# A change to a kernel

A Trainium2 kernel in Tile for eight cores. Each change is traced through the code before it is run; then its result is given, and at the end why.

## The inputs

From the reference program:

~~~python
kernel_name = 'mk_flamingo_gated_d1_seqx_r4_0554d2'
~~~

The reference program's inputs, by name, type and shape, before any split over the cores:

~~~text
x: bfloat16 [8, 256, 256]
ctx_768: bfloat16 [8, 120, 192]
g_xattn: bfloat16 [1]
g_ffn: bfloat16 [1]
L0_xattn_Wq: bfloat16 [256, 512]
L0_xattn_Wk: bfloat16 [192, 512]
L0_xattn_Wv: bfloat16 [192, 512]
L0_xattn_Wout: bfloat16 [512, 256]
L0_xattn_bout: bfloat16 [256]
L0_ffn_gate_w: bfloat16 [256, 8]
L0_ffn_w_gate: bfloat16 [8, 256, 512]
L0_ffn_w_up: bfloat16 [8, 256, 512]
L0_ffn_w_down: bfloat16 [8, 512, 256]
L0_ffn_ws_gate: bfloat16 [256, 512]
L0_ffn_ws_up: bfloat16 [256, 512]
L0_ffn_ws_down: bfloat16 [512, 256]
~~~

## The kernel

This version passes the check below.

~~~python
import concourse.bass as bass
from concourse import mybir
from concourse.libnrt import PhysicalAddress, get_dma_mask_from_physical, logical_to_physical_core_id
from concourse.masks import make_identity
F32 = mybir.dt.float32
BF16 = mybir.dt.bfloat16
ACT = mybir.ActivationFunctionType
ALU = mybir.AluOpType
AX = mybir.AxisListType
HEADS = 8
NCTX = 120
LN_EPS = 1e-5
TOPK_EPS = 1e-20
CAP = 128
def input_shard_spec():
    cores = ("core_a", "core_b", "hbm")
    return {"x": (cores, None, None), "ctx_768": (cores, None, None)}
def kernel(tc, ins, outs):
    nc = tc.nc
    out = outs[0]
    x = ins["x"]
    ctx = ins["ctx_768"]
    from contextlib import ExitStack
    with ExitStack() as es:
        cp = es.enter_context(tc.sbuf_pool(name="const", bufs=1))
        wp = es.enter_context(tc.sbuf_pool(name="work", bufs=1))
        hp = es.enter_context(tc.sbuf_pool(name="hid", bufs=6))
        pp = es.enter_context(tc.psum_pool(name="ps", bufs=6))
        rp = es.enter_context(tc.sbuf_pool(name="rest", bufs=1))
        yp = es.enter_context(tc.psum_pool(name="yps", bufs=1))
        def bank(dt=F32):
            n = 512 if dt == F32 else 1024
            return pp.tile([128, n], dt, name="bank", tag="bank")
        xs = cp.tile([128, 2, 256], BF16, name="xs")
        nc.sync.dma_start(out=xs[:], in_=x[0].rearrange("(p t) h -> p t h", t=2))
        cs = cp.tile([NCTX, 192], BF16, name="cs")
        nc.scalar.dma_start(out=cs[:], in_=ctx[0])
        wk = cp.tile([96, 2, 512], BF16, name="wk")
        nc.sync.dma_start(out=wk[:], in_=ins["L0_xattn_Wk"].rearrange("(p c) n -> p c n", c=2))
        wq = cp.tile([128, 2, 512], BF16, name="wq")
        nc.scalar.dma_start(out=wq[:], in_=ins["L0_xattn_Wq"].rearrange("(p c) n -> p c n", c=2))
        nc.scalar.preload_act_table_set("natural_log_exp_and_others")
        wo = cp.tile([128, 4, 256], BF16, name="wo")
        nc.sync.dma_start(out=wo[:], in_=ins["L0_xattn_Wout"].rearrange("(k p) n -> p k n", p=128))
        gx = cp.tile([128, 2], BF16, name="gx")
        nc.sync.dma_start(out=gx[:, 0:1], in_=ins["g_xattn"][:].partition_broadcast(128))
        nc.sync.dma_start(out=gx[:, 1:2], in_=ins["g_ffn"][:].partition_broadcast(128))
        wv = cp.tile([96, 2, 512], BF16, name="wv")
        nc.sync.dma_start(out=wv[:], in_=ins["L0_xattn_Wv"].rearrange("(p c) n -> p c n", c=2))
        gw = cp.tile([128, 2, 8], BF16, name="gw")
        nc.sync.dma_start(out=gw[:], in_=ins["L0_ffn_gate_w"].rearrange("(p c) e -> p c e", c=2))
        WG, WU, WD = [None] * 9, [None] * 9, [None] * 9
        def shared_in(dst, src, c, n, name):
            dst[0] = cp.tile([128, c, n], BF16, name=name)
            return dst[0], ins[src].rearrange("(p c) n -> p c n", c=c)
        def experts_in(dst, src, c, n, lo, hi):
            tile = cp.tile([128, hi - lo, c, n], BF16, name=f"{src}{lo}")
            for e in range(lo, hi):
                dst[e + 1] = tile[:, e - lo]
            nc.sync.dma_start(out=tile[:], in_=ins[src][lo:hi].rearrange("e (p c) n -> p e c n", c=c))
        for dst, src in ((WG, "L0_ffn_ws_gate"), (WU, "L0_ffn_ws_up")):
            t_, i_ = shared_in(dst, src, 2, 512, src)
            nc.sync.dma_start(out=t_[:], in_=i_)
        bo = cp.tile([1, 256], BF16, name="bo")
        nc.sync.dma_start(out=bo[:], in_=ins["L0_xattn_bout"][:].unsqueeze(0))
        boT = cp.tile([128, 2], BF16, name="boT")
        nc.sync.dma_start(out=boT[:], in_=ins["L0_xattn_bout"].rearrange("(p c) -> p c", c=2))
        experts_in(WG, "L0_ffn_w_gate", 2, 512, 0, 4)
        experts_in(WU, "L0_ffn_w_up", 2, 512, 0, 4)
        experts_in(WD, "L0_ffn_w_down", 4, 256, 0, 4)
        for lo in (4, 6):
            experts_in(WG, "L0_ffn_w_gate", 2, 512, lo, lo + 2)
            experts_in(WU, "L0_ffn_w_up", 2, 512, lo, lo + 2)
        td, di = shared_in(WD, "L0_ffn_ws_down", 4, 256, "wd0")
        nc.sync.dma_start(out=td[:, 0:2], in_=di[:, 0:2])
        experts_in(WD, "L0_ffn_w_down", 4, 256, 4, 6)
        experts_in(WD, "L0_ffn_w_down", 4, 256, 6, 8)
        nc.sync.dma_start(out=td[:, 2:4], in_=di[:, 2:4])
        order = es.enter_context(ExitStack())
        order.enter_context(
            tc.manual_schedule(
                engines={mybir.EngineType.PE, mybir.EngineType.Activation, mybir.EngineType.DVE, mybir.EngineType.Pool}
            )
        )
        ident = cp.tile([128, 128], BF16, name="ident")
        make_identity(nc, ident[:])
        ones = cp.tile([128, 128], BF16, name="ones")
        nc.vector.memset(ones[:], 1.0)
        eps = cp.tile([128, 1], F32, name="eps")
        nc.vector.memset(eps[:], LN_EPS)
        kbd = cp.tile([128, 4, 2, NCTX], BF16, name="kbd")
        nc.vector.memset(kbd[:], 0.0)
        vx = cp.tile([NCTX, 8, 65], BF16, name="vx")
        nc.vector.memset(vx[:, :, 64:65], 1.0)
        upper = cp.tile([128, 128], BF16, name="upper")
        nc.gpsimd.memset(upper[:], 1.0)
        nc.gpsimd.affine_select(
            out=upper[:], in_=upper[:], compare_op=ALU.is_gt, fill=0.0, base=0, pattern=[[1, 128]], channel_multiplier=-1
        )
        ioti = cp.tile([128, 256], mybir.dt.int32, name="ioti")
        nc.gpsimd.iota(ioti[:], pattern=[[1, 256]], base=1, channel_multiplier=0)
        iot = cp.tile([128, 256], BF16, name="iot")
        nc.gpsimd.tensor_copy(iot[:], ioti[:])
        every = cp.tile([128, 7, 2, 256], BF16, name="every")
        nc.gpsimd.memset(every[:], 0.0)
        ioth = cp.tile([128, 512], mybir.dt.float16, name="ioth")
        nc.gpsimd.iota(ioth[:], pattern=[[1, 512]], base=1, channel_multiplier=0, allow_small_or_imprecise_dtypes=True)
        yoP = cp.tile([128, 2, 640], BF16, name="yoP")
        nc.gpsimd.memset(yoP[:], 0.0)
        ones8 = cp.tile([128, 8], F32, name="ones8")
        nc.gpsimd.memset(ones8[:], 1.0)
        offx = wp.tile([128, 9], F32, name="offx")
        nc.gpsimd.memset(offx[:], 0.0)
        spare = yp.tile([128, 512], F32, name="spare", tag="yb0")
        def warm(n):
            for _ in range(n):
                nc.tensor.matmul(spare[:, 0:128], ones[:], ones[:], start=True, stop=True, skip_group_check=True)
        warm(19)
        st1 = wp.tile([128, 2, 6], F32, name="st1")
        mv1 = wp.tile([128, 2, 2], F32, name="mv1")
        rs1 = wp.tile([128, 2], F32, name="rs1")
        xn = wp.tile([128, 2, 256], BF16, name="xn")
        for t in range(2):
            nc.vector.bn_stats(out=st1[:, t, :], in_=xs[:, t, :])
            nc.vector.bn_aggr(out=mv1[:, t, :], in_=st1[:, t, :])
            nc.scalar.activation(rs1[:, t : t + 1], mv1[:, t, 1:2], ACT.Ln, bias=eps[:])
            nc.scalar.activation(rs1[:, t : t + 1], rs1[:, t : t + 1], ACT.Exp, scale=-0.5)
        pxr = bank(BF16)[:, 0:512].rearrange("p (c n) -> p c n", c=2)
        for t in range(2):
            for c in range(2):
                nc.tensor.transpose(pxr[:, c, t * 128 : (t + 1) * 128], xs[:, t, c::2], ident[:])
        pc = bank(BF16)
        pcv = pc[:96, 0:240].rearrange("p (c n) -> p c n", c=2)
        for c in range(2):
            nc.tensor.transpose(pcv[:, c, :], cs[:, c::2], ident[:NCTX, :NCTX])
        cT = cp.tile([96, 2, NCTX], BF16, name="cT")
        nc.vector.tensor_copy(cT[:], pcv)
        def normalize(t):
            nc.vector.tensor_scalar(
                xn[:, t, :], xs[:, t, :], mv1[:, t, 0:1], rs1[:, t : t + 1], ALU.subtract, ALU.mult
            )
        normalize(0)
        xsT = wp.tile([128, 2, 256], BF16, name="xsT")
        nc.vector.tensor_copy(xsT[:, 0, :], pxr[:, 0, :])
        nc.scalar.copy(xsT[:, 1, :], pxr[:, 1, :])
        normalize(1)
        tgc = wp.tile([128, 2], F32, name="tgc")
        tg2 = cp.tile([128, 2], F32, name="tg2")
        tgb = cp.tile([128, 256], BF16, name="tgb")
        nc.gpsimd.memset(tgb[:], 0.0)
        tgbT = wp.tile([128, 2], BF16, name="tgbT")
        warm(3)
        pks = [bank(), bank()]
        def keys(m):
            pkv = pks[m // 2][:, 0:240].rearrange("p (m n) -> p m n", m=2)
            for c in range(2):
                nc.tensor.matmul(pkv[:, m % 2, :], wk[:, c, m * 128 : (m + 1) * 128], cT[:, c, :], start=(c == 0), stop=(c == 1))
        def kcopy_half(m2, a, eng):
            pkv = pks[m2][:, 0:240].rearrange("p (m n) -> p m n", m=2)
            eng(kbd[64 * a : 64 * a + 64, 2 * m2 : 2 * m2 + 2, a, :], pkv[64 * a : 64 * a + 64])
        xT = wp.tile([128, 2, 256], BF16, name="xT")
        def x_t(t):
            ps = bank(BF16)
            for c in range(2):
                nc.tensor.transpose(ps[:, c * 128 : (c + 1) * 128], xn[:, t, c::2], ident[:])
            nc.vector.tensor_copy(xT[:, :, t * 128 : (t + 1) * 128], ps[:, 0:256].rearrange("p (c n) -> p c n", c=2))
        keys(0)
        keys(1)
        kcopy_half(0, 0, nc.scalar.copy)
        kcopy_half(0, 1, nc.scalar.copy)
        x_t(0)
        keys(2)
        keys(3)
        nc.vector.tensor_scalar(tgc[:], gx[:], 30.0, -30.0, ALU.min, ALU.max)
        nc.scalar.activation(tgc[:], tgc[:], ACT.Exp, scale=2.0)
        x_t(1)
        kcopy_half(1, 0, nc.scalar.copy)
        kcopy_half(1, 1, nc.vector.tensor_copy)
        nc.vector.tensor_scalar(tgc[:], tgc[:], 1.0, None, ALU.add)
        nc.vector.reciprocal(tgc[:], tgc[:])
        nc.vector.tensor_scalar(tg2[:], tgc[:], -2.0, 1.0, ALU.mult, ALU.add)
        qT = wp.tile([128, 4, 256], BF16, name="qT")
        def queries(t):
            ps = bank()
            for k in range(4):
                for c in range(2):
                    nc.tensor.matmul(
                        ps[:, k * 128 : (k + 1) * 128], wq[:, c, k * 128 : (k + 1) * 128], xT[:, c, t * 128 : (t + 1) * 128],
                        start=(c == 0), stop=(c == 1),
                    )
            return ps
        def query_copy(t, ps):
            for g in range(2):
                nc.scalar.mul(
                    qT[:, 2 * g : 2 * g + 2, t * 128 : (t + 1) * 128],
                    ps[:, g * 256 : (g + 1) * 256].rearrange("p (m n) -> p m n", m=2), 0.125,
                )
        woT = wp.tile([128, 2, 512], BF16, name="woT")
        wot = yp.tile([128, 1024], BF16, name="wot", tag="yb1")[:].rearrange("p (c n) -> p c n", c=2)
        def wout_t(c):
            for k in range(4):
                nc.tensor.transpose(wot[:, c, k * 128 : (k + 1) * 128], wo[:, k, c::2], ident[:])
            nc.scalar.copy(woT[:, c, :], wot[:, c, :])
        pq0 = queries(0)
        query_copy(0, pq0)
        pq1 = queries(1)
        negm = wp.tile([128, 2, 8], BF16, name="negm")
        eT = wp.tile([NCTX, 2, 8, 128], BF16, name="eT")
        att = wp.tile([128, 2, 512], BF16, name="att")
        rsum = wp.tile([128, 2, 8], F32, name="rsum")
        aT = wp.tile([128, 2, 4, 128], BF16, name="aT")
        pst, pav, pat = {}, {}, {}
        def maxes(t, g):
            psim = bank()
            for pr in range(2):
                k = g * 2 + pr
                nc.tensor.matmul(
                    psim[:, pr * 240 : (pr + 1) * 240], qT[:, k, t * 128 : (t + 1) * 128],
                    kbd[:, k].rearrange("p a n -> p (a n)"), start=True, stop=True,
                )
            nc.vector.tensor_reduce(
                out=negm[:, t, g * 4 : g * 4 + 4], in_=psim[:, 0:480].rearrange("p (h n) -> p h n", h=4),
                axis=AX.X, op=ALU.max, negate=True,
            )
        def sims(t, g):
            pst[t, g] = bank()
            for j in range(4):
                k, a = g * 2 + j // 2, j % 2
                nc.tensor.matmul(
                    pst[t, g][:NCTX, j * 128 : (j + 1) * 128], kbd[:, k, a, :], qT[:, k, t * 128 : (t + 1) * 128],
                    start=(j == 0), stop=False, skip_group_check=True,
                )
        def exps(t, g):
            for j in range(4):
                h = g * 4 + j
                nc.tensor.matmul(
                    pst[t, g][:NCTX, j * 128 : (j + 1) * 128], negm[:, t, h : h + 1].to_broadcast([128, NCTX]), ident[:],
                    start=False, stop=(j == 3), skip_group_check=True,
                )
            nc.scalar.activation(
                eT[:, t, g * 4 : g * 4 + 4, :], pst[t, g][:NCTX, :].rearrange("p (h n) -> p h n", h=4), ACT.Exp
            )
        def av(t, g):
            pav[t, g] = bank()
            for j in range(4):
                h = g * 4 + j
                nc.tensor.matmul(pav[t, g][:, j * 65 : (j + 1) * 65], eT[:, t, h, :], vx[:, h, :], start=True, stop=True)
        def norm(t, g):
            v = pav[t, g][:, 0:260].rearrange("p (h d) -> p h d", h=4)
            r = rsum[:, t, g * 4 : g * 4 + 4]
            nc.vector.reciprocal(r, v[:, :, 64])
            nc.vector.tensor_tensor(
                att[:, t, g * 256 : (g + 1) * 256].rearrange("p (h d) -> p h d", h=4),
                v[:, :, 0:64], r.unsqueeze(2).to_broadcast([128, 4, 64]), ALU.mult,
            )
        def att_t(t, g):
            pat[t, g] = bank(BF16)
            for k in range(2):
                kk = 2 * g + k
                nc.tensor.transpose(pat[t, g][:, k * 128 : (k + 1) * 128], att[:, t, kk * 128 : (kk + 1) * 128], ident[:])
        def att_copy(t, g, eng):
            eng(aT[:, t, 2 * g : 2 * g + 2, :], pat[t, g][:, 0:256].rearrange("p (k n) -> p k n", k=2))
        def wout(t, g):
            for k in range(2 * g, 2 * g + 2):
                nc.tensor.matmul(
                    po[t][:, 0:256], aT[:, t, k, :], wo[:, k, :], start=False, stop=(k == 3), skip_group_check=True
                )
        gws = wp.tile([128, 2, 8], F32, name="gws")
        gwc = wp.tile([128, 2, 2, 8], BF16, name="gwc")
        wps = wp.tile([128, 4, 8], F32, name="wps")
        wpr = wp.tile([128, 4, 2, 8], BF16, name="wpr")
        def high_low(dst, src, eng):
            eng.tensor_copy(dst[:, :, 0, :], src)
            eng.tensor_tensor(dst[:, :, 1, :], src, dst[:, :, 0, :], ALU.subtract)
        def flat(v):
            return v.rearrange("p a e -> p (a e)")
        def centre():
            ps = bank()
            for c in range(2):
                nc.tensor.matmul(ps[:, 0:8], ones[:], gw[:, c, :], start=(c == 0), stop=(c == 1))
            nc.vector.scalar_tensor_tensor(
                gws[:], ps[:, 0:8].unsqueeze(1).to_broadcast([128, 2, 8]), -1.0 / 256.0, gw[:], ALU.mult, ALU.add
            )
            high_low(gwc, gws[:], nc.gpsimd)
        lg = {}
        def wprime():
            ps = bank()[:, 0:64].rearrange("p (k n) -> p k n", k=4)
            for k in range(4):
                for c in range(2):
                    nc.tensor.matmul(
                        ps[:, k, :], woT[:, c, k * 128 : (k + 1) * 128], flat(gwc[:, c]), start=(c == 0), stop=(c == 1)
                    )
            nc.vector.tensor_reduce(
                out=wps[:], in_=ps.rearrange("p k (a e) -> p k e a", a=2), axis=AX.X, op=ALU.add
            )
            high_low(wpr, wps[:], nc.vector)
        def logits_x():
            lg["ps"] = bank()[:, 0:32].rearrange("p (t n) -> p t n", t=2)
            for c in range(2):
                nc.tensor.matmul(
                    lg["ps"], tgbT[:, c : c + 1].to_broadcast([128, 128]),
                    flat(gwc[:, c]).unsqueeze(1).to_broadcast([128, 2, 16]), start=(c == 0), stop=False, skip_group_check=True,
                )
            for t in range(2):
                for c in range(2):
                    nc.tensor.matmul(
                        lg["ps"][:, t, :], xsT[:, c, t * 128 : (t + 1) * 128], flat(gwc[:, c]),
                        start=False, stop=False, skip_group_check=True,
                    )
        def logits_a(t, g):
            for k in range(2 * g, 2 * g + 2):
                nc.tensor.matmul(
                    lg["ps"][:, t, :], aT[:, t, k, :], flat(wpr[:, k]), start=False, stop=(k == 3), skip_group_check=True
                )
        def residual(dst, t, start):
            nc.tensor.matmul(dst, ident[:], xs[:, t, :], start=start, stop=False, skip_group_check=True)
            nc.tensor.matmul(dst, ones[:], tgb[:], start=False, stop=False, skip_group_check=True)
        maxes(0, 0)
        query_copy(1, pq1)
        maxes(0, 1)
        wout_t(0)
        pv = bank()
        for c in range(2):
            nc.tensor.matmul(pv[:NCTX, :], cT[:, c, :], wv[:, c, :], start=(c == 0), stop=(c == 1))
        nc.scalar.activation(
            vx[:, :, 0:64], pv[:NCTX, :].rearrange("p (h d) -> p h d", h=8), ACT.Copy, scale=tg2[:NCTX, 0:1]
        )
        nc.gpsimd.tensor_scalar(tgb[0:1, :], bo[:], tg2[0:1, 0:1], None, ALU.mult)
        nc.gpsimd.tensor_scalar(tgbT[:], boT[:], tg2[:, 0:1], None, ALU.mult)
        wus = cp.tile([128, 2, 512], BF16, name="wus")
        nc.gpsimd.tensor_scalar(wus[:], WU[0][:], tg2[:, 1:2], 1.0, ALU.mult, ALU.mult)
        maxes(1, 0)
        sims(0, 0)
        exps(0, 0)
        maxes(1, 1)
        sims(0, 1)
        exps(0, 1)
        sims(1, 0)
        exps(1, 0)
        sims(1, 1)
        av(0, 0)
        exps(1, 1)
        av(0, 1)
        norm(0, 0)
        wout_t(1)
        po = [yp.tile([128, 512], F32, name=f"po{t}", tag=f"yb{t}") for t in range(2)]
        centre()
        norm(0, 1)
        av(1, 0)
        att_t(0, 0)
        residual(po[0][:, 0:256], 0, True)
        att_copy(0, 0, nc.scalar.copy)
        norm(1, 0)
        att_t(0, 1)
        att_copy(0, 1, nc.scalar.copy)
        av(1, 1)
        norm(1, 1)
        wprime()
        wout(0, 0)
        att_t(1, 0)
        att_copy(1, 0, nc.scalar.copy)
        wout(0, 1)
        logits_x()
        residual(po[1][:, 0:256], 1, True)
        att_t(1, 1)
        att_copy(1, 1, nc.scalar.copy)
        logits_a(0, 0)
        logits_a(0, 1)
        wout(1, 0)
        logits_a(1, 0)
        logits_a(1, 1)
        wout(1, 1)
        x2 = wp.tile([128, 2, 256], BF16, name="x2")
        st2 = wp.tile([128, 2, 6], F32, name="st2")
        mv2 = wp.tile([128, 2, 2], F32, name="mv2")
        rs2 = wp.tile([128, 2], F32, name="rs2")
        hrs = wp.tile([128, 2], F32, name="hrs")
        nmr = wp.tile([128, 2], F32, name="nmr")
        x2T = wp.tile([128, 2, 256], BF16, name="x2T")
        def stats2(t):
            nc.vector.bn_stats(out=st2[:, t, :], in_=po[t][:, 0:256])
            nc.vector.bn_aggr(out=mv2[:, t, :], in_=st2[:, t, :])
        def rstd2(t):
            nc.scalar.activation(rs2[:, t : t + 1], mv2[:, t, 1:2], ACT.Ln, bias=eps[:])
            nc.scalar.activation(rs2[:, t : t + 1], rs2[:, t : t + 1], ACT.Exp, scale=-0.5)
        def transposed(src, t, dst, eng):
            ps = bank(BF16)
            for c in range(2):
                nc.tensor.transpose(ps[:, c * 128 : (c + 1) * 128], src[:, t, c::2], ident[:])
            eng(dst[:, :, t * 128 : (t + 1) * 128], ps[:, 0:256].rearrange("p (c n) -> p c n", c=2))
        y = bank()[:].rearrange("p (t n) -> p t n", t=2)
        def again(t, steps):
            terms = [(ident[:], xs[:, t, :]), (ones[:], tgb[:])] + [(aT[:, t, k, :], wo[:, k, :]) for k in range(4)]
            for i in steps:
                nc.tensor.matmul(
                    y[:, t, :], *terms[i], start=(t == 0 and i == 0), stop=False, skip_group_check=True
                )
        def negmean(t):
            nc.vector.scalar_tensor_tensor(nmr[:, t : t + 1], mv2[:, t, 0:1], -1.0, rs2[:, t : t + 1], ALU.mult, ALU.mult)
        def second_norm(t):
            nc.scalar.activation(
                x2[:, t, :], po[t][:, 0:256], ACT.Identity, bias=nmr[:, t : t + 1], scale=rs2[:, t : t + 1]
            )
        lgs = wp.tile([128, 2, 8], F32, name="lgs")
        mx = wp.tile([128, 2, 8], F32, name="mx")
        mr = wp.tile([128, 2, 8], F32, name="mr")
        mask = wp.tile([128, 2, 8], BF16, name="mask")
        again(0, range(6))
        stats2(0)
        rstd2(0)
        nc.vector.tensor_reduce(out=lgs[:], in_=lg["ps"].rearrange("p t (a e) -> p t e a", a=2), axis=AX.X, op=ALU.add)
        negmean(0)
        second_norm(0)
        for t in range(2):
            nc.vector.max(out=mx[:, t, :], in_=lgs[:, t, :])
        stats2(1)
        rstd2(1)
        nc.vector.memset(mx[:, :, 2:8], 3.0e38)
        for t in range(2):
            nc.vector.match_replace(out=mr[:, t, :], in_to_replace=mx[:, t, :], in_values=lgs[:, t, :], imm_value=-3.0e38)
        nc.vector.tensor_tensor(mask[:], mr[:], lgs[:], ALU.not_equal)
        nc.vector.tensor_scalar(x2[:, 1, :], po[1][:, 0:256], mv2[:, 1, 0:1], rs2[:, 1:2], ALU.subtract, ALU.mult)
        junk = wp.tile([128, 1], F32, name="junk")
        nc.scalar.activation(junk[:], rs2[:, 1:2], ACT.Silu)
        dl = wp.tile([128, 2, 8], F32, name="dl")
        ppos = bank()
        pposv = ppos[:, 0:16].rearrange("p (t e) -> p t e", t=2)
        nc.tensor.matmul(pposv[:, 0, :], upper[:], mask[:, 0, :], start=True, stop=True)
        nc.tensor.matmul(pposv[:, 1, :], ones[:], mask[:, 0, :], start=True, stop=False)
        nc.tensor.matmul(pposv[:, 1, :], upper[:], mask[:, 1, :], start=False, stop=True)
        for t in range(2):
            nc.tensor.matmul(ppos[:, 32:40], ones[:], mask[:, t, :], start=(t == 0), stop=(t == 1))
        again(1, range(2))
        slot = wp.tile([128, 2, 8], F32, name="slot")
        nc.vector.scalar_tensor_tensor(slot[:], pposv, 1.0, mask[:], ALU.add, ALU.mult)
        cnt = wp.tile([1, 8], mybir.dt.int32, name="cnt")
        tot = wp.tile([1, 9], mybir.dt.int32, name="tot")
        G = cp.tile([128, 8, 2, CAP], BF16, name="G")
        def onehot(e):
            for t in range(2):
                nc.vector.tensor_scalar(G[:, e, t, :], iot[:, 0:CAP], slot[:, t, e : e + 1], None, ALU.is_equal)
        def onehot_pool(e):
            for t in range(2):
                nc.gpsimd.tensor_scalar(G[:, e, t, :], iot[:, 0:CAP], slot[:, t, e : e + 1], None, ALU.is_equal)
        onehot(0)
        nc.vector.tensor_scalar(cnt[:], ppos[0:1, 32:40], float(CAP), 1.0, ALU.min, ALU.max)
        transposed(x2, 0, x2T, nc.vector.tensor_copy)
        nc.vector.tensor_tensor(dl[:], lgs[:], mx[:, :, 0:1].to_broadcast([128, 2, 8]), ALU.subtract)
        nc.vector.scalar_tensor_tensor(
            dl[:], dl[:], 0.5, rs2[:].unsqueeze(2).to_broadcast([128, 2, 8]), ALU.mult, ALU.mult
        )
        transposed(x2, 1, x2T, nc.scalar.copy)
        for e in range(2, 8):
            onehot_pool(e)
        onehot(1)
        nc.vector.tensor_copy(tot[:, 0:8], ppos[0:1, 32:40])
        nc.vector.tensor_tensor_scan(offx[:, 1:9], ones8[:], ppos[:, 32:40], 0.0, ALU.mult, ALU.add)
        oint = wp.tile([1, 8], mybir.dt.int32, name="oint")
        nc.vector.tensor_copy(oint[:], offx[0:1, 0:8])
        nc.vector.tensor_reduce(out=tot[:, 8:9], in_=ppos[0:1, 32:40], axis=AX.X, op=ALU.max)
        xgp = bank()
        gbank, ubank = [bank(), bank()], [bank(), bank()]
        sp = yp.tile([128, 512], F32, name="sp", tag="yb0")
        yop = yp.tile([128, 512], F32, name="yop", tag="yb1")
        sgs, hids = {}, {}
        def activate(key, b):
            sgs[key] = hp.tile([128, 512], BF16, name="sg", tag="sg")
            nc.scalar.activation(sgs[key][:], gbank[b][:], ACT.Silu)
        def product(key, b):
            hids[key] = hp.tile([128, 512], BF16, name="hd", tag="hd")
            nc.vector.tensor_tensor(hids[key][:], ubank[b][:], sgs[key][:], ALU.mult)
        def shared_mm(half, ps, w):
            for j in range(2):
                for c in range(2):
                    nc.tensor.matmul(
                        ps[:, j * 256 : (j + 1) * 256], w[:, c, half * 2 + j :: 4], x2T[:, c, :], start=(c == 0), stop=(c == 1)
                    )
        xgs = {}
        def load_widths():
            _, ns = nc.values_load_multi_w_load_instructions(
                cnt[0:1, 0:8], engines=[mybir.EngineType.PE], min_val=1, max_val=CAP,
                skip_runtime_bounds_check_because="cnt is clamped to 1 .. CAP when it is written",
            )
            regs = [nc.tensor.shape_register(e) for e in range(8)]
            for e in range(0, 8, 4):
                nc.tensor.move_shape(regs[e : e + 4], [[(1, n)] for n in ns[e : e + 4]])
            return regs
        def gather(e, dynamic=True):
            for c in range(2):
                for t in range(2):
                    o, r = xgp[:, c * CAP : (c + 1) * CAP], G[:, e, t, :]
                    if dynamic:
                        o, r = o.shape_from_register(widths[e]), r.shape_from_register(widths[e])
                    nc.tensor.matmul(o, x2[:, t, c::2], r, start=(t == 0), stop=(t == 1), skip_group_check=True)
            xgs[e] = hp.tile([128, 2, CAP], BF16, name="xg", tag="xg")
            nc.scalar.copy(xgs[e][:], xgp[:, 0 : 2 * CAP].rearrange("p (c n) -> p c n", c=2))
        th = wp.tile([128, 2, 8], F32, name="th")
        pd = wp.tile([128, 2, 8], F32, name="pd")
        pe_ = wp.tile([128, 2, 8], F32, name="pe")
        pm = wp.tile([128, 2, 8], F32, name="pm")
        ss = wp.tile([128, 2, 2], F32, name="ss")
        den = wp.tile([128, 2], F32, name="den")
        rd = wp.tile([128, 2], F32, name="rd")
        wt = wp.tile([128, 2, 8], F32, name="wt")
        def weights():
            nc.vector.tensor_scalar(pd[:], th[:], -1.0, 1.0, ALU.mult, ALU.add)
            nc.vector.reciprocal(pd[:], pd[:])
            nc.vector.scalar_tensor_tensor(pe_[:], th[:], 1.0, pd[:], ALU.add, ALU.mult)
            nc.vector.tensor_tensor(pm[:], pe_[:], mask[:], ALU.mult)
            nc.vector.tensor_reduce(out=ss[:, 0, :], in_=pe_[:], axis=AX.X, op=ALU.add)
            nc.vector.tensor_reduce(out=ss[:, 1, :], in_=pm[:], axis=AX.X, op=ALU.add)
            nc.vector.scalar_tensor_tensor(den[:], ss[:, 0, :], TOPK_EPS, ss[:, 1, :], ALU.mult, ALU.add)
            nc.vector.reciprocal(rd[:], den[:])
            nc.vector.scalar_tensor_tensor(
                wt[:], pm[:], tg2[:, 1:2], rd[:].unsqueeze(2).to_broadcast([128, 2, 8]), ALU.mult, ALU.mult
            )
        mk = wp.tile([128, 2, 8], F32, name="mk")
        psl = wp.tile([128, 2, 8], F32, name="psl")
        smx = wp.tile([128, 2, 8], F32, name="smx")
        wab = wp.tile([128, 2, 2], F32, name="wab")
        scr = wp.tile([128, 8], F32, name="scr")
        sg2 = wp.tile([128, 2, 2, 512], BF16, name="sg2")
        sgw = wp.tile([128, 2, 512], BF16, name="sgw")
        ssb = wp.tile([128, 4, 256], BF16, name="ssb")
        def packed_slots():
            nc.vector.scalar_tensor_tensor(mk[:], slot[:], float(CAP), mask[:], ALU.is_le, ALU.mult)
            nc.vector.tensor_tensor(psl[:], slot[:], offx[:, 0:8].unsqueeze(1).to_broadcast([128, 2, 8]), ALU.add)
            nc.vector.tensor_tensor(psl[:], psl[:], mk[:], ALU.mult)
            for t in range(2):
                nc.vector.max(out=smx[:, t, :], in_=psl[:, t, :])
            for t in range(2):
                for j in range(2):
                    nc.vector.scalar_tensor_tensor(
                        scr[:], psl[:, t, :], smx[:, t, j : j + 1], wt[:, t, :], ALU.is_equal, ALU.mult,
                        accum_out=wab[:, t, j : j + 1],
                    )
        def scatter_rows(t):
            for j in range(2):
                nc.vector.tensor_scalar(
                    sg2[:, t, j, :], ioth[:], smx[:, t, j : j + 1], wab[:, t, j : j + 1], ALU.is_equal, ALU.mult
                )
            nc.gpsimd.tensor_tensor(sgw[:, t, :], sg2[:, t, 0, :], sg2[:, t, 1, :], ALU.add)
        def scatter_weights():
            v = xgp[:].bitcast(BF16).rearrange("p (q n) -> p q n", q=4)
            for q in range(4):
                for t in range(2):
                    nc.tensor.transpose(v[:, q, t * 128 : (t + 1) * 128], sgw[:, t, q * 128 : (q + 1) * 128], ident[:])
            nc.vector.tensor_copy(ssb[:], v)
        def shared_down(half):
            hd = hids[f"s{half}"]
            for j in range(2):
                m = half * 2 + j
                for t in range(2):
                    nc.tensor.matmul(
                        y[:, t, :], hd[:, j * 256 + t * 128 : j * 256 + (t + 1) * 128], WD[0][:, m, :],
                        start=False, stop=False, skip_group_check=True,
                    )
        def bank_of(e):
            return e % 2
        def gate_up(e):
            b = bank_of(e)
            for ps, w in ((gbank[b], WG[e + 1]), (ubank[b], WU[e + 1])):
                for m in range(4):
                    for c in range(2):
                        nc.tensor.matmul(
                            ps[:, m * CAP : (m + 1) * CAP].shape_from_register(widths[e]), w[:, c, m::4],
                            xgs[e][:, c, :].shape_from_register(widths[e]),
                            start=(c == 0), stop=(c == 1), skip_group_check=True,
                        )
            activate(e, b)
        def down(e):
            o = yot[e % 2][:, 0 : 2 * CAP].rearrange("p (c n) -> p c n", c=2)
            for c in range(2):
                for m in range(4):
                    d, r = o[:, c, :], hids[e][:, m * CAP : (m + 1) * CAP]
                    if e >= 2:
                        d, r = d.shape_from_register(widths[e]), r.shape_from_register(widths[e])
                    nc.tensor.matmul(
                        d, WD[e + 1][:, m, c * 128 : (c + 1) * 128], r, start=(m == 0), stop=(m == 3), skip_group_check=True
                    )
            if e == 0:
                _, offs[:] = nc.values_load_multi_w_load_instructions(
                    oint[0:1, 0:8], engines=[mybir.EngineType.Activation], min_val=0, max_val=512,
                    skip_runtime_bounds_check_because="sums of counts, 512 in all",
                )
            nc.scalar.copy(yoP[:, :, bass.ds(offs[e], CAP)], o)
        offs = []
        yot = [sp, yop]
        yos = wp.tile([128, 4, 256], BF16, name="yos")
        def turn(q):
            ps = [gbank[0], ubank[0], gbank[1], ubank[1]][q][:].bitcast(BF16)
            for c in range(2):
                nc.tensor.transpose(ps[:, c * 128 : (c + 1) * 128], yoP[:, c, q * 128 : (q + 1) * 128], ident[:])
            (nc.scalar.copy if q % 2 == 0 else nc.vector.tensor_copy)(yos[:, q, :], ps[:, 0:256])
        def scatter(q):
            for t in range(2):
                nc.tensor.matmul(
                    y[:, t, :], ssb[:, q, t * 128 : (t + 1) * 128], yos[:, q, :], start=False, stop=(q == 3), skip_group_check=True
                )
        trio = [mybir.EngineType.PE, mybir.EngineType.Activation, mybir.EngineType.DVE]
        bounded = "counts of 256 tokens"
        gather(0, dynamic=False)
        nc.scalar.activation(th[:], dl[:], ACT.Tanh)
        shared_mm(0, gbank[0], WG[0])
        activate("s0", 0)
        shared_mm(0, ubank[0], wus)
        widths = load_widths()
        gather(1)
        shared_mm(1, gbank[1], WG[0])
        activate("s1", 1)
        shared_mm(1, ubank[1], wus)
        product("s0", 0)
        weights()
        gate_up(0)
        product("s1", 1)
        packed_slots()
        product(0, 0)
        for i in range(1, 8):
            if i + 1 < 8:
                gather(i + 1)
            gate_up(i)
            if i == 7:
                product(6, 0)
            if i in (1, 2):
                again(1, range(2 * i, 2 * i + 2))
            if i == 6:
                most = nc.values_load(
                    tot[0:1, 8:9], engines=trio, min_val=0, max_val=256, skip_runtime_bounds_check_because=bounded
                )
            if i < 6:
                product(i, i % 2)
            if i in (1, 2):
                scatter_rows(i - 1)
            if i >= 2:
                down(i - 2)
            if i == 6:
                scatter_weights()
        down(6)
        product(7, 1)
        shared_down(0)
        shared_down(1)
        down(7)
        for q in range(4):
            turn(q)
        for q in range(4):
            scatter(q)
        def rest(e):
            g2 = rp.tile([128, 2, 128], BF16, name="g2", tag="g2")
            for t in range(2):
                nc.vector.tensor_scalar(g2[:, t, :], iot[:, CAP : CAP + 128], slot[:, t, e : e + 1], None, ALU.is_equal)
            for c in range(2):
                for t in range(2):
                    nc.tensor.matmul(xgp[:, c * 128 : (c + 1) * 128], x2[:, t, c::2], g2[:, t, :], start=(t == 0), stop=(t == 1))
            xg = rp.tile([128, 2, 128], BF16, name="xg2", tag="xg2")
            nc.scalar.copy(xg[:], xgp[:, 0:256].rearrange("p (c n) -> p c n", c=2))
            for ps, w in ((gbank[0], WG[e + 1]), (ubank[0], WU[e + 1])):
                for m in range(4):
                    for c in range(2):
                        nc.tensor.matmul(
                            ps[:, m * 128 : (m + 1) * 128], w[:, c, m::4], xg[:, c, :], start=(c == 0), stop=(c == 1)
                        )
            sg = rp.tile([128, 512], BF16, name="sg", tag="rsg")
            nc.scalar.activation(sg[:], gbank[0][:], ACT.Silu)
            hd = rp.tile([128, 512], BF16, name="hd", tag="rhd")
            nc.vector.tensor_tensor(hd[:], ubank[0][:], sg[:], ALU.mult)
            for t in range(2):
                nc.vector.tensor_scalar(g2[:, t, :], g2[:, t, :], wt[:, t, e : e + 1], None, ALU.mult)
                nc.tensor.matmul(sp[:, t * 128 : (t + 1) * 128], g2[:, t, :], ident[:], start=True, stop=True)
            sb = rp.tile([128, 2, 128], BF16, name="ssb", tag="rssb")
            nc.vector.tensor_copy(sb[:], sp[:, 0:256].rearrange("p (t n) -> p t n", t=2))
            for m in range(4):
                nc.tensor.matmul(
                    yop[:, 0:256], hd[:, m * 128 : (m + 1) * 128], WD[e + 1][:, m, :], start=(m == 0), stop=(m == 3)
                )
            yo = rp.tile([128, 256], BF16, name="yo", tag="ryo")
            nc.scalar.copy(yo[:], yop[:, 0:256])
            for t in range(2):
                nc.tensor.matmul(y[:, t, :], sb[:, t, :], yo[:], start=False, stop=True, skip_group_check=True)
        with tc.If(most > CAP, preferred_fallthrough_block=False):
            for e in range(8):
                n = nc.values_load(
                    tot[0:1, e : e + 1], engines=trio, min_val=0, max_val=256, skip_runtime_bounds_check_because=bounded
                )
                with tc.If(n > CAP):
                    rest(e)
        order.close()
        ob = wp.tile([128, 2, 256], BF16, name="ob")
        with tc.collective(replica_groups=[list(range(8))], shared_outs=[every[:]], sems=2) as cc:
            for t in range(2):
                nc.scalar.copy(ob[:, t, :], y[:, t, :])
            for arm in tc.SwitchCoreId([mybir.EngineType.Pool], n=128):
                rank = arm.logical % 8
                base = arm.logical - rank
                root = logical_to_physical_core_id(base, arm.node_id_4)
                if rank:
                    dst = PhysicalAddress.from_phys(root, node_id=arm.node_id_4)
                    for t in range(2):
                        cc.remote_dma(
                            every[:, rank - 1, t, :], ob[:, t, :], remote_sem=cc.sems[t],
                            pid=dst.pnc, routing_id=dst.rid,
                            dma_engine_mask=get_dma_mask_from_physical(arm.pa.phys, root),
                        )
                else:
                    inc = 0
                    for r in range(1, 8):
                        src = logical_to_physical_core_id(base + r, arm.node_id_4)
                        inc += bin(get_dma_mask_from_physical(src, root)).count("1")
                    cc.wait_entry_barrier(synchronizes=[every[:]])
                    for t in range(2):
                        cc.wait_inc(cc.sems[t], inc, acquire=[every[:, :, t, :]])
        ov = out.rearrange("r (p t) h -> p r t h", t=2)
        for t in range(2):
            nc.sync.dma_start(out=ov[:, 0, t, :], in_=ob[:, t, :])
            nc.scalar.dma_start(out=ov[:, 1:8, t, :], in_=every[:, :, t, :])
~~~

## The check

Each version is built for the chip and then run in the instruction-level simulator with its race detector on. The run must end, and the outputs must be finite and agree with the reference within bounds. A version can fail by a data race, a semaphore race, a deadlock, NaN or inf, wrong values, a read of memory that it has not written, or a refusal by the build. The simulator fills memory that was never written with NaN and refuses most reads of bytes that still belong to an earlier tile. Tile gives a tile its slot at its first write; tiles of one tag take their slots in the order in which the code first writes them, while other ready work may be reordered; a deadlock over slots is found when the kernel is built.

## Change 1, to the kernel above

~~~diff
--- before.py
+++ after.py
@@ -411,8 +411,12 @@
         nc.vector.tensor_reduce(out=lgs[:], in_=lg["ps"].rearrange("p t (a e) -> p t e a", a=2), axis=AX.X, op=ALU.add)
         negmean(0)
         second_norm(0)
+        dl = wp.tile([128, 2, 8], F32, name="dl")
+        pe_ = wp.tile([128, 2, 8], F32, name="pe")
+        ss = wp.tile([128, 2, 2], F32, name="ss")
         for t in range(2):
             nc.vector.max(out=mx[:, t, :], in_=lgs[:, t, :])
+        nc.vector.tensor_tensor(dl[:], lgs[:], mx[:, :, 0:1].to_broadcast([128, 2, 8]), ALU.subtract)
         stats2(1)
         rstd2(1)
         nc.vector.memset(mx[:, :, 2:8], 3.0e38)
@@ -420,9 +424,12 @@
             nc.vector.match_replace(out=mr[:, t, :], in_to_replace=mx[:, t, :], in_values=lgs[:, t, :], imm_value=-3.0e38)
         nc.vector.tensor_tensor(mask[:], mr[:], lgs[:], ALU.not_equal)
         nc.vector.tensor_scalar(x2[:, 1, :], po[1][:, 0:256], mv2[:, 1, 0:1], rs2[:, 1:2], ALU.subtract, ALU.mult)
+        for t in range(2):
+            nc.scalar.activation(
+                pe_[:, t, :], dl[:, t, :], ACT.Exp, scale=rs2[:, t : t + 1], accum_out=ss[:, 0, t : t + 1]
+            )
         junk = wp.tile([128, 1], F32, name="junk")
         nc.scalar.activation(junk[:], rs2[:, 1:2], ACT.Silu)
-        dl = wp.tile([128, 2, 8], F32, name="dl")
         ppos = bank()
         pposv = ppos[:, 0:16].rearrange("p (t e) -> p t e", t=2)
         nc.tensor.matmul(pposv[:, 0, :], upper[:], mask[:, 0, :], start=True, stop=True)
@@ -430,7 +437,7 @@
         nc.tensor.matmul(pposv[:, 1, :], upper[:], mask[:, 1, :], start=False, stop=True)
         for t in range(2):
             nc.tensor.matmul(ppos[:, 32:40], ones[:], mask[:, t, :], start=(t == 0), stop=(t == 1))
-        again(1, range(2))
+        again(1, range(6))
         slot = wp.tile([128, 2, 8], F32, name="slot")
         nc.vector.scalar_tensor_tensor(slot[:], pposv, 1.0, mask[:], ALU.add, ALU.mult)
         cnt = wp.tile([1, 8], mybir.dt.int32, name="cnt")
@@ -445,11 +452,7 @@
         onehot(0)
         nc.vector.tensor_scalar(cnt[:], ppos[0:1, 32:40], float(CAP), 1.0, ALU.min, ALU.max)
         transposed(x2, 0, x2T, nc.vector.tensor_copy)
-        nc.vector.tensor_tensor(dl[:], lgs[:], mx[:, :, 0:1].to_broadcast([128, 2, 8]), ALU.subtract)
-        nc.vector.scalar_tensor_tensor(
-            dl[:], dl[:], 0.5, rs2[:].unsqueeze(2).to_broadcast([128, 2, 8]), ALU.mult, ALU.mult
-        )
-        transposed(x2, 1, x2T, nc.scalar.copy)
+        transposed(x2, 1, x2T, nc.vector.tensor_copy)
         for e in range(2, 8):
             onehot_pool(e)
         onehot(1)
@@ -463,9 +466,12 @@
         sp = yp.tile([128, 512], F32, name="sp", tag="yb0")
         yop = yp.tile([128, 512], F32, name="yop", tag="yb1")
         sgs, hids = {}, {}
-        def activate(key, b):
+        def activate(key, b, dynamic=False):
             sgs[key] = hp.tile([128, 512], BF16, name="sg", tag="sg")
-            nc.scalar.activation(sgs[key][:], gbank[b][:], ACT.Silu)
+            o, i = (v[:].rearrange("p (m n) -> p m n", m=4) for v in (sgs[key], gbank[b]))
+            if dynamic:
+                o, i = o.shape_from_register(blocks[key]), i.shape_from_register(blocks[key])
+            nc.scalar.activation(o, i, ACT.Silu)
         def product(key, b):
             hids[key] = hp.tile([128, 512], BF16, name="hd", tag="hd")
             nc.vector.tensor_tensor(hids[key][:], ubank[b][:], sgs[key][:], ALU.mult)
@@ -478,13 +484,19 @@
         xgs = {}
         def load_widths():
             _, ns = nc.values_load_multi_w_load_instructions(
-                cnt[0:1, 0:8], engines=[mybir.EngineType.PE], min_val=1, max_val=CAP,
+                cnt[0:1, 0:8], engines=[mybir.EngineType.PE, mybir.EngineType.Activation], min_val=1, max_val=CAP,
                 skip_runtime_bounds_check_because="cnt is clamped to 1 .. CAP when it is written",
             )
             regs = [nc.tensor.shape_register(e) for e in range(8)]
+            blks = [nc.scalar.shape_register(e) for e in range(8)]
             for e in range(0, 8, 4):
                 nc.tensor.move_shape(regs[e : e + 4], [[(1, n)] for n in ns[e : e + 4]])
-            return regs
+                nc.scalar.move_shape(blks[e : e + 4], [[(1, n), (CAP, 4)] for n in ns[e : e + 4]])
+            _, offs = nc.values_load_multi_w_load_instructions(
+                oint[0:1, 0:8], engines=[mybir.EngineType.Activation], min_val=0, max_val=512,
+                skip_runtime_bounds_check_because="sums of counts, 512 in all",
+            )
+            return regs, blks, offs
         def gather(e, dynamic=True):
             for c in range(2):
                 for t in range(2):
@@ -494,26 +506,10 @@
                     nc.tensor.matmul(o, x2[:, t, c::2], r, start=(t == 0), stop=(t == 1), skip_group_check=True)
             xgs[e] = hp.tile([128, 2, CAP], BF16, name="xg", tag="xg")
             nc.scalar.copy(xgs[e][:], xgp[:, 0 : 2 * CAP].rearrange("p (c n) -> p c n", c=2))
-        th = wp.tile([128, 2, 8], F32, name="th")
-        pd = wp.tile([128, 2, 8], F32, name="pd")
-        pe_ = wp.tile([128, 2, 8], F32, name="pe")
         pm = wp.tile([128, 2, 8], F32, name="pm")
-        ss = wp.tile([128, 2, 2], F32, name="ss")
         den = wp.tile([128, 2], F32, name="den")
         rd = wp.tile([128, 2], F32, name="rd")
         wt = wp.tile([128, 2, 8], F32, name="wt")
-        def weights():
-            nc.vector.tensor_scalar(pd[:], th[:], -1.0, 1.0, ALU.mult, ALU.add)
-            nc.vector.reciprocal(pd[:], pd[:])
-            nc.vector.scalar_tensor_tensor(pe_[:], th[:], 1.0, pd[:], ALU.add, ALU.mult)
-            nc.vector.tensor_tensor(pm[:], pe_[:], mask[:], ALU.mult)
-            nc.vector.tensor_reduce(out=ss[:, 0, :], in_=pe_[:], axis=AX.X, op=ALU.add)
-            nc.vector.tensor_reduce(out=ss[:, 1, :], in_=pm[:], axis=AX.X, op=ALU.add)
-            nc.vector.scalar_tensor_tensor(den[:], ss[:, 0, :], TOPK_EPS, ss[:, 1, :], ALU.mult, ALU.add)
-            nc.vector.reciprocal(rd[:], den[:])
-            nc.vector.scalar_tensor_tensor(
-                wt[:], pm[:], tg2[:, 1:2], rd[:].unsqueeze(2).to_broadcast([128, 2, 8]), ALU.mult, ALU.mult
-            )
         mk = wp.tile([128, 2, 8], F32, name="mk")
         psl = wp.tile([128, 2, 8], F32, name="psl")
         smx = wp.tile([128, 2, 8], F32, name="smx")
@@ -522,18 +518,31 @@
         sg2 = wp.tile([128, 2, 2, 512], BF16, name="sg2")
         sgw = wp.tile([128, 2, 512], BF16, name="sgw")
         ssb = wp.tile([128, 4, 256], BF16, name="ssb")
-        def packed_slots():
+        def small():
+            nc.vector.tensor_tensor(pm[:], pe_[:], mask[:], ALU.mult)
             nc.vector.scalar_tensor_tensor(mk[:], slot[:], float(CAP), mask[:], ALU.is_le, ALU.mult)
             nc.vector.tensor_tensor(psl[:], slot[:], offx[:, 0:8].unsqueeze(1).to_broadcast([128, 2, 8]), ALU.add)
+            yield
+            nc.vector.tensor_reduce(out=ss[:, 1, :], in_=pm[:], axis=AX.X, op=ALU.add)
             nc.vector.tensor_tensor(psl[:], psl[:], mk[:], ALU.mult)
+            yield
+            nc.vector.scalar_tensor_tensor(den[:], ss[:, 0, :], TOPK_EPS, ss[:, 1, :], ALU.mult, ALU.add)
             for t in range(2):
                 nc.vector.max(out=smx[:, t, :], in_=psl[:, t, :])
+            nc.vector.reciprocal(rd[:], den[:])
+            yield
+            nc.vector.scalar_tensor_tensor(
+                wt[:], pm[:], tg2[:, 1:2], rd[:].unsqueeze(2).to_broadcast([128, 2, 8]), ALU.mult, ALU.mult
+            )
+            yield
             for t in range(2):
                 for j in range(2):
                     nc.vector.scalar_tensor_tensor(
                         scr[:], psl[:, t, :], smx[:, t, j : j + 1], wt[:, t, :], ALU.is_equal, ALU.mult,
                         accum_out=wab[:, t, j : j + 1],
                     )
+            yield
+        smalls = small()
         def scatter_rows(t):
             for j in range(2):
                 nc.vector.tensor_scalar(
@@ -567,7 +576,7 @@
                             xgs[e][:, c, :].shape_from_register(widths[e]),
                             start=(c == 0), stop=(c == 1), skip_group_check=True,
                         )
-            activate(e, b)
+            activate(e, b, dynamic=True)
         def down(e):
             o = yot[e % 2][:, 0 : 2 * CAP].rearrange("p (c n) -> p c n", c=2)
             for c in range(2):
@@ -578,13 +587,7 @@
                     nc.tensor.matmul(
                         d, WD[e + 1][:, m, c * 128 : (c + 1) * 128], r, start=(m == 0), stop=(m == 3), skip_group_check=True
                     )
-            if e == 0:
-                _, offs[:] = nc.values_load_multi_w_load_instructions(
-                    oint[0:1, 0:8], engines=[mybir.EngineType.Activation], min_val=0, max_val=512,
-                    skip_runtime_bounds_check_because="sums of counts, 512 in all",
-                )
             nc.scalar.copy(yoP[:, :, bass.ds(offs[e], CAP)], o)
-        offs = []
         yot = [sp, yop]
         yos = wp.tile([128, 4, 256], BF16, name="yos")
         def turn(q):
@@ -600,44 +603,41 @@
         trio = [mybir.EngineType.PE, mybir.EngineType.Activation, mybir.EngineType.DVE]
         bounded = "counts of 256 tokens"
         gather(0, dynamic=False)
-        nc.scalar.activation(th[:], dl[:], ACT.Tanh)
         shared_mm(0, gbank[0], WG[0])
         activate("s0", 0)
         shared_mm(0, ubank[0], wus)
-        widths = load_widths()
+        widths, blocks, offs = load_widths()
         gather(1)
+        next(smalls)
         shared_mm(1, gbank[1], WG[0])
         activate("s1", 1)
+        next(smalls)
         shared_mm(1, ubank[1], wus)
         product("s0", 0)
-        weights()
+        next(smalls)
         gate_up(0)
+        gather(2)
         product("s1", 1)
-        packed_slots()
-        product(0, 0)
+        next(smalls)
         for i in range(1, 8):
-            if i + 1 < 8:
-                gather(i + 1)
             gate_up(i)
-            if i == 7:
-                product(6, 0)
-            if i in (1, 2):
-                again(1, range(2 * i, 2 * i + 2))
+            if i + 2 < 8:
+                gather(i + 2)
             if i == 6:
                 most = nc.values_load(
                     tot[0:1, 8:9], engines=trio, min_val=0, max_val=256, skip_runtime_bounds_check_because=bounded
                 )
-            if i < 6:
-                product(i, i % 2)
-            if i in (1, 2):
-                scatter_rows(i - 1)
+            product(i - 1, (i - 1) % 2)
+            if i == 1:
+                next(smalls)
+            if i in (2, 3):
+                scatter_rows(i - 2)
             if i >= 2:
                 down(i - 2)
-            if i == 6:
-                scatter_weights()
         down(6)
+        scatter_weights()
+        shared_down(0)
         product(7, 1)
-        shared_down(0)
         shared_down(1)
         down(7)
         for q in range(4):
~~~

### Trace

1. Hunks in order.
 - `dl`, `pe_`, `ss` (work pool, bufs=1) are allocated earlier. `dl` is computed right after `max`.
 - Two Exp activations write `pe_[:, t, :]` and `ss[:, 0, t]` through `accum_out`. The old `dl` scaling and `th`/`pd` go.
 - `again(1, range(2))` becomes `range(6)`. The second `transposed` copy moves to DVE.
 - `activate` gains `dynamic`: output `sgs[key]` (pool `hid`, tag `sg`, 6 slots) and input `gbank[b]` are viewed as 4×128 and cut by `blocks[key]`.
 - `load_widths` loads counts on PE and Activation, makes Activation shape registers, and loads `offs` early.
 - `weights` and `packed_slots` become the generator `small`, stepped by five `next` calls.
 - `gate_up` calls `activate(e, b, dynamic=True)`. `down` loses its load of `offs`.
 - The main loop is reordered: gathers two ahead, `product(i - 1)`, `scatter_rows` at i = 2 and 3, `scatter_weights` after `down(6)`.

2. Are the new softmax weights right? The old path was th = tanh(d·rs2/2), then (1+th)/(1−th) = exp(d·rs2). The new path is Exp of `dl` with `scale=rs2[:, t : t + 1]`, the same value, at most 1 since `dl` ≤ 0. `dl` reads column 0 of `mx`, written by `max`, and the memset of `mx[:, :, 2:8]` leaves that column alone. `rs2[:, 1:2]` is written by `rstd2(1)` before either Exp. The Trainium skill says the accumulator output adds the fp32 results along the free dim, which is what the removed reduce into `ss[:, 0, :]` produced. A `[128,1]` pointer scale is legal on ScalarE. This closes.

3. Does `again(1, range(6))` find its operands? It reads `aT[:, 1, 0..3, :]`, written by `att_copy(1, 0)` and `att_copy(1, 1)` before `wout(1, 1)`. All six matmuls have start=False, because only t = 0 with i = 0 starts in bank `y`, and `again(0, range(6))` ran earlier. The later calls for steps 2..5 are removed from the loop, so no term is added twice. Closed.

4. Is every stage of `small` reached in time? The five `next` calls come after `gather(1)`, after `activate("s1", 1)`, after `product("s0", 0)`, after `product("s1", 1)`, and at i = 1. They emit `pm`/`mk`/`psl`; the reduce and mask; `den`/`smx`/`rd`; `wt`; `wab`. The first `scatter_rows(0)` is at i = 2, after `wab`. The fifth yield exists, so no StopIteration arises.

5. Do the bank reuses still follow their readers? `gate_up(0)` rewrites bank pair 0 after `activate("s0", 0)` and `product("s0", 0)`. `gate_up(1)` rewrites pair 1 after `product("s1", 1)`. In trip i, `gate_up(i)` takes pair i%2 and `product(i - 1)` reads the other. At i = 4: pair 0 is written for expert 4, after `product(2, 0)` was emitted at i = 3. At i = 7: pair 1 is written, after `product(5, 1)` at i = 6; `product(6, 0)` follows. `product(7, 1)` comes after the loop. `scatter_weights` overwrites `xgp` after `gather(7)` at i = 5 has been copied out. These orders hold.

6. Can tag slots block? `hd` keeps `s0` and `s1` live to the end, leaving four slots. `product(4)` at i = 5 is the seventh `hd`; `down(0)`, `down(1)` and `down(2)` were issued at i = 2, 3 and 4, so slots are free. `xg` tiles: at i = 5 `gather(7)` needs a slot, and tiles 0..4 have been read by their `gate_up`. No cycle.

7. Which bytes does the dynamic activation write? `blks` gets `[(1, n), (CAP, 4)]`: four blocks of n columns at pitch 128, with n between 1 and 128. The view is `"p (m n) -> p m n"` of a 512-column tile, so the shapes match. For expert 0 with n = 64, written columns are 0–63, 128–191, 256–319 and 384–447. Columns 64–127 and the three like gaps are not written. The passing version wrote `sgs[key][:]` in full.

8. Does anything else fill those gaps before a read? `product` is unchanged: `nc.vector.tensor_tensor(hids[key][:], ubank[b][:], sgs[key][:], ALU.mult)`, which reads all 512 columns of `sgs[key]`. Each `activate` call takes a new tile from tag `sg`. There is no memset of `sg` tiles, and the only static calls, `s0` and `s1`, write their own tiles. Question: might the slot already be covered? The tag has six slots; `s0` and `s1` take the first two. The next tiles, for the experts, either lie on slots never used or on one released by `s0` or `s1`. In the first case the gap holds the NaN fill; in the second it holds another tile's bytes. Both are reads that the check refuses or catches.

9. Contrast with the other operands. `ubank` gaps are finite because `shared_mm` writes all 512 columns of the same tile, which lives on for all experts. `xgp` is filled by `gather(0, dynamic=False)`, and `sp`/`yop` by the static `down(0)` and `down(1)`. `sg` has no such fill, since it is reallocated per expert.

10. Could all widths be 128? There are 256 tokens, two experts each: 512 assignments over 8 experts, a mean of 64. For every count to reach 128 the sum would have to be 1024. So some expert has n < 128 on any input, and most do. The gap read is certain.

11. Where does a NaN from the gap go? `hids[0]` takes it in columns n..127; `down(0)` has no dynamic cut for e < 2, so PSUM columns n..127 of `sp` become NaN, and `nc.scalar.copy(yoP[:, :, bass.ds(offs[e], CAP)], o)` carries it to `yoP`. The next expert overwrites from `offs[1]`, and columns past 512 are not turned, so the outputs might stay finite. That does not save the read in `product(0, 0)`, nor the later experts' reads on recycled slots.

12. Remaining: `oint` is written by DVE before `load_widths`, so moving the offset load is sound. `transposed(x2, 1, ...)` on DVE reads PSUM bf16 into SBUF, which is legal. How many registers Activation has for the counts, shapes and offsets the Trainium skill does not say.

13. Forecast: the first fault met is `product(0, 0)` (or the first expert with n < 128) reading `sgs[e]` columns that the width-limited Silu left unwritten. It is certain on every schedule. It is a read of memory never written, or on recycled slots of an earlier tile's data; reporting it as a NaN on the way is the nearest alternative.

Verdict before the run: it reads memory that it has not written, or goes out of bounds (chance of passing: 10 in 100).

### Result

The version read memory that it had not written, or went out of bounds.

~~~text
concourse.bass_interp.WorkerFailure: Worker process crashed during simulation: 1 (exit code 1), 2 (exit code 1), 3 (exit code 1), 4 (exit code 1), 5 (exit code 1), 6 (exit code 1), 7 (exit code 1), 8 (exit code 1)
Worker 1 raised RuntimeError: Attempt to read data for sbuf tensor sg_698 (id: 101) accessed memory that's partially uninitialized
(The other workers' errors are in this exception's `raised`, and on stderr.)
~~~

## Trying a fix

Steps 7 and 8 found this. Worker 1's "sg_698", id 101, is likely `sgs[0]`; "partially uninitialized" names the columns past n. A fill that outlives each expert is one cure, so the experts reuse the shared experts' fully written tiles, paired with `ubank[b]`; `product` has no other partial operand.

~~~diff
--- before.py
+++ after.py
@@ -468,5 +468,5 @@
         sgs, hids = {}, {}
         def activate(key, b, dynamic=False):
-            sgs[key] = hp.tile([128, 512], BF16, name="sg", tag="sg")
+            sgs[key] = sgs[f"s{b}"] if dynamic else hp.tile([128, 512], BF16, name="sg", tag="sg")
             o, i = (v[:].rearrange("p (m n) -> p m n", m=4) for v in (sgs[key], gbank[b]))
             if dynamic:
~~~

The Silus for `s0` and `s1` write all 512 columns, so every gap in a reused tile stays finite. Two tiles serve instead of ten. Each rewrite now waits for the product two experts earlier, which is already emitted before that `gate_up`, so no cycle arises. A fault in the offsets, the dynamic shapes or the new softmax values could still be hidden, but the traced orders hold. Chance of passing: 86 in 100.

The patched version passed the check.

The pass confirms that lasting, fully written tiles give every full-width `product` written bytes; the version was not run on a chip. The patch cures the fault and keeps the width-limited Silu. The tails now hold old finite values in place of unwritten bytes; they are still not this expert's results, and the columns within the width are computed as before. It gives up the six-slot rotation: a Silu cannot overlap the product that last read its tile. "Each rewrite now waits for the product two experts earlier" is false for experts 0 and 1: they wait for `product("s0", 0)` and `product("s1", 1)`.

## Why change 1 failed

The deciding rule is the check's: no read of unwritten bytes. Before the change `activate` filled `sgs[key][:]` whole, which protected the full-width `product`.

On a chip. The unwritten tails look harmless (not run). A matmul is `lhsT.T @ rhs`, so a bad moving column spoils only its own output column. `down` cuts the moving operand to n for e >= 2, and each tail copied to `yoP` is overwritten from the next offset or lies at column 512 or later, which `turn` never reads. Only the checker objects.

The trace in hindsight. The forecast was right, by the real cause, and steps 7, 8 and 10 decided it. One sentence of step 8 is too narrow, though nothing rests on it: eight expert tiles share six slots, so at least two lie on slots that earlier experts used, neither never used nor released by `s0` or `s1`. Step 10's "and most do" outruns its arithmetic: 512 assignments force only at least four of eight counts to be below 128, and the real counts are not printed. The result settles step 8's doubt about which kind of read is met first: the message says partially uninitialized. Step 11's view that outputs might stay finite was not run, but the column overwrites support it. Step 12 left Activation's register supply open; the patched version keeps those loads and passes.

To carry over. When a write into a freshly allocated tile is narrowed to a runtime width, check that every reader is narrowed likewise, or that the remaining bytes it reads are written in that same tile before the read, as by an earlier full write.
